# A change to a kernel

A Trainium2 kernel in raw Bass. Each change is traced through the code before it is run; then its result is given, and at the end why.

## The kernel

This version passes the check below. Parts that the changes do not touch are left out, as marked.

~~~python
from contextlib import ExitStack
import numpy as np
import concourse.bass as bass
from concourse import mybir
F32 = mybir.dt.float32
F32R = mybir.dt.float32r
ALU = mybir.AluOpType
ACT = mybir.ActivationFunctionType
AX = mybir.AxisListType
P = 128
D = 256
KT = D // P
EPS = 1e-5
CHUNK = 512
def stage_identity(nc, ident):
    with ExitStack() as ctx:
        cleared = ctx.enter_context(nc.semaphore("ident_cleared"))
        block = ctx.enter_context(nc.Block())
        @block.gpsimd
        def _(pool):
            nc.gpsimd.memset(ident[:, :], 0.0).then_inc(cleared, 1)
            pool.wait_ge(cleared, 1)
            nc.gpsimd.affine_select(out=ident[:, :], in_=ident[:, :], compare_op=ALU.not_equal, fill=1.0, base=0,
# ... lines 24 to 116 stand in the diff
        rec = ctx.enter_context(nc.sbuf_tensor("factor_records", [P, pairs, 8, D], F32R))
        turned = ctx.enter_context(nc.psum_tensor("factor_turned", [P, 2, CHUNK], F32))
        factors_in = ctx.enter_context(nc.semaphore("factors_in"))
        nat_high = ctx.enter_context(nc.semaphore("nat_high"))
        nat_low = ctx.enter_context(nc.semaphore("nat_low"))
        turned_done = ctx.enter_context(nc.semaphore("factor_turned_done"))
        turned_high = ctx.enter_context(nc.semaphore("factor_turned_high"))
        turned_low = ctx.enter_context(nc.semaphore("factor_turned_low"))
        stored = ctx.enter_context(nc.semaphore("factors_stored"))
        block = ctx.enter_context(nc.Block())
        @block.sync
        def _(sp):
            for i, f in enumerate((u, v)):
                sp.dma_start(nat[i][:, :, :], f.rearrange("(c p) d -> p c d", p=P)).then_inc(factors_in, 16)
            for c in range(pairs):
                sp.wait_ge(nat_low, c + 1)
                sp.wait_ge(turned_low, c + 1)
                sp.dma_start(packed[c], rec[:, c, :, :].rearrange("p r d -> p (r d)").bitcast(F32)).then_inc(stored, 16)
            sp.wait_ge(stored, 16 * pairs)
        @block.tensor
        def _(pe):
            pe.wait_ge(factors_in, 32)
            for c in range(pairs):
                if c >= 2:
                    pe.wait_ge(turned_low, c - 1)
                for i in range(2):
                    for k in range(KT):
                        last = nc.tensor.transpose(turned[:, c % 2, i * D + k * P:i * D + (k + 1) * P],
                                                   nat[i][:, c, k * P:(k + 1) * P], ident[:, :])
                last.then_inc(turned_done, 1)
        @block.scalar
        def _(act):
            act.wait_ge(factors_in, 32)
            for c in range(pairs):
                for i in range(2):
                    last = nc.scalar.activation(rec[:, c, 4 + 2 * i, :], nat[i][:, c, :], ACT.Copy)
                    last.then_inc(nat_high, 1)
                act.wait_ge(turned_done, c + 1)
                nc.scalar.activation(rec[:, c, 0:3:2, :], turned[:, c % 2, :].rearrange("p (i d) -> p i d", i=2),
                                     ACT.Copy).then_inc(turned_high, 1)
        @block.vector
        def _(dve):
            dve.wait_ge(factors_in, 32)
            for c in range(pairs):
                dve.wait_ge(nat_high, 2 * c + 2)
                nc.vector.tensor_tensor(rec[:, c, 5, :], nat[0][:, c, :], rec[:, c, 4, :].bitcast(F32), ALU.subtract)
                nc.vector.tensor_tensor(rec[:, c, 7, :], nat[1][:, c, :], rec[:, c, 6, :].bitcast(F32),
                                        ALU.subtract).then_inc(nat_low, 1)
                dve.wait_ge(turned_high, c + 1)
                nc.vector.tensor_tensor(rec[:, c, 1:4:2, :], turned[:, c % 2, :].rearrange("p (i d) -> p i d", i=2),
                                        rec[:, c, 0:3:2, :].bitcast(F32), ALU.subtract).then_inc(turned_low, 1)
def stage_pairs(nc, x, x1, zh, zl, packed, ident, waited, batches, seq, pairs):
    SCALE = 0.03125
    R = 64
# ... lines 171 to 175 left out
    with ExitStack() as ctx:
        def sb(n, shape, dt):
            return ctx.enter_context(nc.sbuf_tensor(n, shape, dt))
        def sem(n):
            return ctx.enter_context(nc.semaphore(n))
# ... lines 181 to 191 left out
        f_ps = ctx.enter_context(nc.psum_tensor("f_ps", [P, 2, 2, CHUNK], F32))
        acc = ctx.enter_context(nc.psum_tensor("acc", [P, 2, CHUNK], F32))
        misc = ctx.enter_context(nc.psum_tensor("misc", [P, 2, CHUNK], F32))
# ... lines 195 to 209 left out
        block = ctx.enter_context(nc.Block())
# ... lines 211 to 216 left out
        def _(sp):
# ... lines 218 to 221 left out
            def stacks(slot, turn):
# ... lines 223 to 226 left out
                for part in (v_high, v_low):
                    sp.dma_start(part[slot][R:P, 0, :].bitcast(F32),
                                 part[slot][0:R, 0, :].bitcast(F32)).then_inc(v_moved, 16)
                    sp.dma_start(part[slot][0:R, 1, :].bitcast(F32),
                                 part[slot][R:P, 1, :].bitcast(F32)).then_inc(v_moved, 16)
# ... lines 232 to 243 left out
        def _(pool):
            nc.gpsimd.memset(msg_high[:, :, :].bitcast(F32), 0.0).then_inc(primed, 1)
            nc.gpsimd.memset(msg_low[:, :, :].bitcast(F32), 0.0).then_inc(msg_low_ready, 2)
            with pool.Fori(0, batches, 1) as b:
                pool.dma_start(total[:, :, :], x_b[bass.ds(b, 1)].rearrange("o p t d -> (o p) t d")).then_inc(x_in, 16)
                pool.wait_ge(misc_read, (b * pairs + pairs) * JOBS + NEW + 4)
                pool.sem_inc(waited, 1)
                pool.dma_start(x1_b[bass.ds(b, 1)].rearrange("o p t d -> (o p) t d"), total[:, :, :]).then_inc(x1_out, 16)
                pool.wait_ge(x1_out, b * 16 + 16)
        @block.tensor
        def _(pe):
            def f_step(par, s):
                kind, blk, chunk = s // 16, s % 16 // 2, s % 2
                rows = slice(blk * P, (blk + 1) * P)
# ... lines 258 to 352 left out
        def _(act):
            def msg_split(c, turn):
                act.wait_ge(acc_ready, turn * 4 + c + 1)
                kind, chunk = c // 2, c % 2
                nc.scalar.activation(msg_high[:, kind, chunk * CHUNK:(chunk + 1) * CHUNK], acc[:, chunk, :],
                                     ACT.Copy, scale=SCALE).then_inc(msg_high_ready, 1)
# ... lines 359 to 377 left out
        def _(dve):
            def low(c, turn):
# ... lines 380 to 382 left out
                nc.vector.scalar_tensor_tensor(msg_low[:, kind, cols], acc[:, chunk, :], SCALE,
                                               msg_high[:, kind, cols].bitcast(F32), ALU.mult,
                                               ALU.subtract).then_inc(msg_low_ready, 1)
            def keep_proj(p, count):
                which, chunk = p // 2, p % 2
                dve.wait_ge(misc_ready, count + 1)
                nc.vector.tensor_scalar(proj[:, which, chunk * CHUNK:(chunk + 1) * CHUNK], misc[:, p % 2, :], SCALE,
                                        None, ALU.mult).then_inc(misc_read, 1)
            def split(slot, which, turn, count):
# ... lines 392 to 395 left out
                for h in range(2):
                    rows = slice(h * R, (h + 1) * R)
                    nc.vector.tensor_copy(high[rows, h, :], proj[rows, which, :]).then_inc(split_high, 1)
                dve.wait_ge(split_high, turn * 4 + 2 * which + 2)
                for h in range(2):
                    rows = slice(h * R, (h + 1) * R)
# ... lines 402 to 410 left out
            def add_g(g, count):
                dve.wait_ge(misc_ready, count + 1)
                part = total[:, 2 * g:2 * g + 2, :]
                nc.vector.tensor_tensor(part, misc[:, g % 2, :].rearrange("p (j d) -> p j d", j=2), part,
                                        ALU.add).then_inc(misc_read, 1)
# ... lines 416 to 446 left out
HD = 16
BIG = -1.0e37
def stage_qkv(nc, zh, zl, wq, wk, wv, qk_high, qk_low, v_aug, ident, ntok):
    CH = ntok // CHUNK
    HIGH0, LOW0 = 6, 4
    with ExitStack() as ctx:
        def sb(n, shape, dt):
            return ctx.enter_context(nc.sbuf_tensor("qkv_" + n, shape, dt))
        def sem(n):
            return ctx.enter_context(nc.semaphore("qkv_" + n))
# ... lines 457 to 467 left out
        turned, v_ready, stored = sem("turned"), sem("v_ready"), sem("stored")
        block = ctx.enter_context(nc.Block())
        @block.sync
        def _(sp):
            sp.sem_inc(stored, 16)
            for i, w in enumerate((wq, wk, wv)):
                sp.dma_start(raw[:, i, :, :], w.rearrange("(k p) n -> p k n", p=P)).then_inc(w_in, 16)
            with sp.Fori(0, CH // 2, 1) as half:
                c0 = half * 2
                for par in range(2):
                    c = c0 + par
                    sp.wait_ge(low_ready, LOW0 + c * 4 + 4)
                    for dst, src in ((qk_high, high[par]), (qk_low, low[par])):
                        sp.dma_start(dst.rearrange("(j p) n -> p j n", p=P)[:, :, bass.ds(c * CHUNK, CHUNK)],
                                     src[:, :, :].bitcast(F32)).then_inc(stored, 16)
                    sp.wait_ge(v_ready, 1 + c * 2 + 2)
                    sp.dma_start(v_aug.rearrange("(t p) n -> p t n", p=P)[:, bass.ds(c * 4, 4), :],
                                 v_rows[par][:, :, :, :].rearrange("p t h e -> p t (h e)")).then_inc(stored, 16)
            sp.wait_ge(stored, 16 + 48 * CH)
        @block.gpsimd
        def _(pool):
            for i in range(2):
                nc.gpsimd.memset(v_rows[i][:, :, :, HD:], 1.0).then_inc(ones_set, 1)
        @block.tensor
        def _(pe):
            pe.sem_inc(turned, 1)
            pe.wait_ge(w_split, 3)
            with pe.Fori(0, CH, 1) as c:
# ... lines 496 to 509 left out
                for ct in range(2):
# ... lines 511 to 513 left out
                    last.then_inc(turned, 1)
        @block.scalar
        def _(act):
            act.sem_inc(high_ready, HIGH0)
            act.wait_ge(w_in, 48)
            for i in range(3):
                nc.scalar.activation(w_high[:, i, :, :], raw[:, i, :, :], ACT.Copy).then_inc(w_rounded, 1)
            with act.Fori(0, CH // 2, 1) as half:
                c0 = half * 2
                for par in range(2):
                    c = c0 + par
                    act.wait_ge(turned, 1 + c * 2)
                    for j in range(2):
                        act.wait_ge(proj_ready, c * 6 + j + 1)
                        nc.scalar.activation(v_t[:, j, :], ps[:, j, :], ACT.Copy).then_inc(high_ready, 1)
                    act.wait_ge(stored, 16 + c0 * 48)
                    for j in range(4):
                        act.wait_ge(proj_ready, c * 6 + j + 3)
                        nc.scalar.activation(high[par][:, j, :], ps[:, j + 2, :], ACT.Copy,
                                             scale=(HD ** -0.5 if j < 2 else 1.0)).then_inc(high_ready, 1)
        @block.vector
        def _(dve):
            dve.sem_inc(low_ready, LOW0)
            dve.sem_inc(v_ready, 1)
            for i in range(3):
                dve.wait_ge(w_rounded, i + 1)
                nc.vector.tensor_tensor(w_low[:, i, :, :], raw[:, i, :, :], w_high[:, i, :, :].bitcast(F32),
                                        ALU.subtract).then_inc(w_split, 1)
# ... lines 542 to 557 left out
def stage_attention(nc, qk_high, qk_low, v_aug, o_raw, ident, waited, batches, seq):
# ... lines 559 to 569 left out
    AHEAD = 2
    PER = NU // NG
    EARLY = 4
    with ExitStack() as ctx:
        def sb(n, shape, dt):
            return ctx.enter_context(nc.sbuf_tensor("att_" + n, shape, dt))
        def sem(n):
            return ctx.enter_context(nc.semaphore("att_" + n))
# ... lines 578 to 594 left out
        block = ctx.enter_context(nc.Block())
        O_READY0, O_KEPT0 = 4, 2
        @block.sync
        def _(sp):
            def load(slot, turn):
                b, hq = turn // HQ, turn % HQ
                if isinstance(turn, int):
                    b = b % batches
                    def rows(d, base):
                        return d[base + hq * 64:base + hq * 64 + 64, b * seq:(b + 1) * seq]
                    v_src = v_aug[b * seq:(b + 1) * seq, hq * P:(hq + 1) * P]
                else:
                    b = b % batches
                    def rows(d, base):
# ... lines 609 to 641 left out
        def _(pool):
            nc.gpsimd.memset(mask[:, :], 0.0).then_inc(mask_set, 1)
            pool.wait_ge(mask_set, 1)
            nc.gpsimd.affine_select(out=mask[:, CHUNK - P:], in_=mask[:, CHUNK - P:], compare_op=ALU.is_ge, fill=BIG,
                                    base=0, pattern=[[-1, P]], channel_multiplier=1).then_inc(mask_set, 1)
            pool.wait_ge(mask_set, 2)
            for i in range(2, SLOTS):
                nc.gpsimd.memset(q_stack[i][:, :, :].bitcast(F32), 0.0).then_inc(set_up[i], 1)
                pool.wait_ge(set_up[i], 1)
                nc.gpsimd.memset(k_stack[i][96:97, :, :].bitcast(F32), 1.0).then_inc(set_up[i], 1)
                pool.wait_ge(set_up[i], 2)
            with pool.Fori(0, TURNS, 1) as turn:
                for g in DIAG:
                    kb = GROUPS[g][0]
                    pool.wait_ge(exp_ready, turn * (2 * NG) + 2 * g + 2)
                    pool.sem_inc(waited, 1)
                    part = probs[:, g % (AHEAD + 1), :, kb % 4 * P:kb % 4 * P + P]
                    nc.gpsimd.affine_select(out=part, in_=part, compare_op=ALU.is_ge, fill=0.0, base=0,
                                            pattern=[[0, 4], [1, P]], channel_multiplier=-1).then_inc(sel_ready, 1)
# ... lines 661 to 772 left out
        def _(dve):
# ... lines 774 to 788 left out
            def negate(par, turn, before):
# ... lines 790 to 795 left out
                nc.vector.tensor_scalar(top_t[:, :], s_ps[0:4 * NB, 0, 0:P], -1.0, None,
                                        ALU.mult).then_inc(max_done, 1)
# ... lines 798 to 811 left out
def stage_router(nc, zh, zl, router, weights, ident, ntok):
    T = ntok // P
    CH = ntok // CHUNK
    E = EXPERTS
    with ExitStack() as ctx:
        def sb(n, shape, dt=F32):
            return ctx.enter_context(nc.sbuf_tensor("router_" + n, shape, dt))
        def sem(n):
            return ctx.enter_context(nc.semaphore("router_" + n))
# ... lines 821 to 835 left out
        turned, step, less_ready, expo_ready = sem("turned"), sem("step"), sem("less_ready"), sem("expo_ready")
        block = ctx.enter_context(nc.Block())
        @block.sync
        def _(sp):
            sp.dma_start(raw[:, :, :], router.rearrange("(k p) e -> p k e", p=P)).then_inc(w_in, 16)
        @block.tensor
        def _(pe):
            pe.wait_ge(step, 2)
            for c in range(CH):
                if c >= 2:
                    pe.wait_ge(kept, c - 1)
                n = 0
                for k in range(KT):
                    for w, z in ((w_high, zh), (w_high, zl), (w_low, zh)):
                        last = nc.tensor.matmul(ps[0:E, c % 2, :], w[:, k, :], z[:, k, c * CHUNK:(c + 1) * CHUNK],
                                                start=(n == 0), stop=(n == 5))
                        n += 1
                last.then_inc(logits_ready, 1)
            pe.wait_ge(kept, CH)
            for t in range(T):
                last = nc.tensor.transpose(lg[:, t, :], logits_t[:, t * P:(t + 1) * P], ident[0:E, 0:E])
            last.then_inc(turned, 1)
        @block.scalar
        def _(act):
            for c in range(CH):
                act.wait_ge(logits_ready, c + 1)
                nc.scalar.activation(logits_t[:, c * CHUNK:(c + 1) * CHUNK], ps[0:E, c % 2, :],
                                     ACT.Copy).then_inc(kept, 1)
            act.wait_ge(less_ready, 1)
            nc.scalar.activation(expo[:, :, :], less[:, :, :], ACT.Exp).then_inc(expo_ready, 1)
        @block.vector
        def _(dve):
# ... lines 868 to 877 left out
            dve.wait_ge(turned, 1)
            link(nc.vector.tensor_reduce(top[:, :, :].rearrange("p t o -> p (t o)"), lg[:, :, :], AX.X, ALU.max))
            nc.vector.tensor_tensor(less[:, :, :], lg[:, :, :], wide(top[:, :, :]), ALU.subtract).then_inc(less_ready, 1)
# ... lines 881 to 894 left out
def stage_experts(nc, zh, zl, ew1, ew2, ew3, weights, norm_w, x1, out, waited, ntok):
# ... lines 896 to 901 left out
    with ExitStack() as ctx:
        def sb(n, shape, dt=F32):
            return ctx.enter_context(nc.sbuf_tensor("moe_" + n, shape, dt))
        def sem(n):
            return ctx.enter_context(nc.semaphore("moe_" + n))
# ... lines 907 to 928 left out
        row_in, rows_in, summed, ms_done, rms_done = sem("row_in"), sem("rows_in"), sem("summed"), sem("ms_done"), sem("rms_done")
        inv_done, scaled, finished, stored = (
            sem("inv_done"), sem("scaled"), sem("finished"), sem("stored"))
        block = ctx.enter_context(nc.Block())
        sources = (ew1, ew3, ew2)
        @block.sync
        def _(sp):
# ... lines 936 to 939 left out
            sp.sem_inc(stored, 16)
# ... lines 941 to 944 left out
            def rows(d, q):
                return d.rearrange("(t p) d -> p t d", p=P)[:, bass.ds(q * ROWS, ROWS), :]
            sp.dma_start(w_row[:, :], norm_w.rearrange("(o d) -> o d", o=1).broadcast_to([P, D])).then_inc(row_in, 16)
            sp.dma_start(x1_in[:, :, :], rows(x1, 0)).then_inc(rows_in, 16)
            with sp.Fori(0, INNER, 1) as q:
                sp.wait_ge(finished, (q + 1) * ROWS)
                sp.sem_inc(waited, 1)
                sp.dma_start(rows(out, q), res[:, :, :]).then_inc(stored, 16)
                sp.dma_start(x1_in[:, :, :], rows(x1, (q + 1) % INNER)).then_inc(rows_in, 16)
                sp.wait_ge(stored, 16 + q * 16 + 16)
                sp.sem_inc(waited, 1)
            sp.wait_ge(rows_in, 16 * (INNER + 1))
        @block.gpsimd
        def _(pool):
            def split(slot, e):
                pool.wait_ge(raw_in, e * 48 + 48)
                pool.sem_inc(waited, 1)
                nc.gpsimd.tensor_copy(w_high[slot][:, :, :, :], raw[:, :, :, :]).then_inc(w_rounded, 1)
                pool.wait_ge(w_rounded, e + 1)
                nc.gpsimd.tensor_tensor(w_low[slot][:, :, :, :], raw[:, :, :, :], w_high[slot][:, :, :, :].bitcast(F32),
                                        ALU.subtract).then_inc(w_ready, 1)
            split(0, 0)
            split(1, 1)
            with pool.Fori(0, EXPERTS // 2 - 1, 1) as half:
                for par in range(2):
                    pool.wait_ge(down_ready, (half * 2 + par + 1) * (2 * INNER))
                    split(par, half * 2 + par + 2)
# ... lines 972 to 1006 left out
        def _(act):
# ... lines 1008 to 1016 left out
            def root(turn):
                act.wait_ge(ms_done, turn - LAST)
                nc.scalar.activation(rms[:, :], ms[:, :], ACT.Sqrt).then_inc(rms_done, 1)
# ... lines 1020 to 1037 left out
        def _(dve):
            def low(j, turn):
                dve.wait_ge(high_done, turn * 4 + j + 1)
                nc.vector.tensor_tensor(g_low[:, j, :], gate[:, j % 2, :], g_high[:, j, :].bitcast(F32),
                                        ALU.subtract).then_inc(low_done, 1)
            def gated(turn):
                for j in range(4):
                    dve.wait_ge(low_done, 1 + turn * 4 + max(j - 1, 0))
                    dve.wait_ge(silu_done, turn * 4 + j + 1)
                    nc.vector.tensor_tensor(gate[:, j % 2, :], up[:, j % 2, 1, :], silu[:, j % 2, :],
                                            ALU.mult).then_inc(gate_done, 1)
# ... lines 1049 to 1051 left out
            def add(turn):
                dve.wait_ge(added, 1 + turn * ROWS)
                for c in range(2):
                    dve.wait_ge(down_ready, turn * 2 + c + 1)
                    for i in range(TILES):
                        tile = turn % INNER * ROWS + c * TILES + i
                        part = moe[:, bass.ds(tile, 1), :].rearrange("p o d -> p (o d)")
                        by = weights[:, bass.ds(tile, 1), bass.ds(turn // INNER, 1)].rearrange("p o e -> p (o e)")
                        nc.vector.scalar_tensor_tensor(part, down[:, c, i, :], by, part, ALU.mult,
                                                       ALU.add).then_inc(added, 1)
            def mean_squares(turn):
                dve.wait_ge(summed, (turn - LAST) * ROWS)
                nc.vector.tensor_scalar(ms[:, :], sums[:, :], 1.0 / D, EPS, ALU.mult, ALU.add).then_inc(ms_done, 1)
            def invert(turn):
                dve.wait_ge(rms_done, turn - LAST)
                nc.vector.reciprocal(inv[:, :], rms[:, :]).then_inc(inv_done, 1)
            def finish(turn):
                q = turn - LAST
                dve.wait_ge(rows_in, q * 16)
                dve.wait_ge(stored, 16 + q * 16 - 16)
                dve.wait_ge(inv_done, q)
                for i in range(ROWS):
                    tile = (turn - 1) % INNER * ROWS + i
                    nc.vector.scalar_tensor_tensor(res[:, i, :].rearrange("p (o d) -> p o d", o=1),
                                                   moe[:, bass.ds(tile, 1), :], inv[:, i:i + 1],
                                                   w_row[:, :].rearrange("p (o d) -> p o d", o=1),
                                                   ALU.mult, ALU.mult).then_inc(scaled, 1)
                for i in range(ROWS):
                    dve.wait_ge(scaled, (q - 1) * ROWS + i + 1)
                    nc.vector.tensor_tensor(res[:, i, :], res[:, i, :], x1_in[:, i, :], ALU.add).then_inc(finished, 1)
# ... lines 1082 to 1089 left out
            with dve.Fori(LAST + 1, LAST + INNER, 1) as turn:
                gated(turn)
                mean_squares(turn)
                add(turn)
# ... lines 1094 to 1098 left out
def stage_attention_out(nc, o_raw, z_rows, wo, norm_w, hh, hl, h_out, ident, batches, seq):
    ntok = batches * seq
    T = ntok // P
    HQ = HEADS // 4
    with ExitStack() as ctx:
        def sb(n, shape, dt=F32):
            return ctx.enter_context(nc.sbuf_tensor("ao_" + n, shape, dt))
        def sem(n):
            return ctx.enter_context(nc.semaphore("ao_" + n))
        raw = sb("raw", [P, KT, D])
        w_high = sb("w_high", [P, KT, D], F32R)
        w_low = sb("w_low", [P, KT, D], F32R)
# ... lines 1111 to 1113 left out
        o_high = sb("o_high", [P, 2, KT, P], F32R)
        o_low = sb("o_low", [P, 2, KT, P], F32R)
# ... lines 1116 to 1120 left out
        scaled = sb("scaled", [P, 2, D])
        h = sb("h", [P, 4, D])
        t1 = ctx.enter_context(nc.psum_tensor("ao_t1", [P, 2, CHUNK], F32))
        t2 = ctx.enter_context(nc.psum_tensor("ao_t2", [P, 1, CHUNK], F32))
        prod = ctx.enter_context(nc.psum_tensor("ao_prod", [P, 3, CHUNK], F32))
        t3 = ctx.enter_context(nc.psum_tensor("ao_t3", [P, 2, CHUNK], F32))
# ... lines 1127 to 1130 left out
        scaled_done, h_done, t3_ready = sem("scaled_done"), sem("h_done"), sem("t3_ready")
        h_high_done, h_low_done = sem("h_high_done"), sem("h_low_done")
        stored = [sem(f"stored{i}") for i in range(4)]
        z_in = [sem(f"z_in{i}") for i in range(2)]
        z = sb("z", [P, 2, 4, D])
        block = ctx.enter_context(nc.Block())
        @block.sync
        def _(sp):
            def load_z(c):
                sp.dma_start(z[:, c % 2, :, :], z_rows.rearrange("(t p) d -> p t d", p=P)[:, 4 * c:4 * c + 4, :]
                             ).then_inc(z_in[c % 2], 16)
            sp.dma_start(raw[:, :, :], wo.rearrange("(k p) n -> p k n", p=P)).then_inc(w_in, 16)
            sp.dma_start(w_row[:, :], norm_w.rearrange("(o d) -> o d", o=1).broadcast_to([P, D])).then_inc(w_in, 16)
            load_z(0)
            load_z(1)
            for t in range(T):
                sp.wait_ge(h_done, t + 1)
                if t % 4 == 3 and t + 4 < T - 1:
                    load_z(t // 4 + 2)
                sp.dma_start(h_out[t * P:(t + 1) * P, :], h[:, t % 4, :]).then_inc(stored[t % 4], 16)
            for i in range(4):
                sp.wait_ge(stored[i], 16 * (T // 4))
        @block.tensor
        def _(pe):
            def turn_heads(t):
# ... lines 1156 to 1158 left out
                for hq in range(HQ):
                    last = nc.tensor.transpose(t1[:, t % 2, hq * P:(hq + 1) * P],
                                               o_raw[:, t * P // seq * HQ + hq, at:at + P], ident[:, :])
                last.then_inc(t1_ready, 1)
            def turn_rows(t):
# ... lines 1164 to 1166 left out
                for k in range(KT):
                    last = nc.tensor.transpose(t2[:, 0, k * P:(k + 1) * P], o_rows[:, t % 2, k * P:(k + 1) * P],
                                               ident[:, :])
                last.then_inc(t2_ready, 1)
            def product(t):
                pe.wait_ge(o_low_done, t + 1)
                if t >= 3:
                    pe.wait_ge(scaled_done, t - 2)
                n = 0
                for k in range(KT):
# ... lines 1177 to 1181 left out
            def turn_h(t):
                pe.wait_ge(h_done, t + 1)
                if t >= 2:
                    pe.wait_ge(h_low_done, t - 1)
                for k in range(KT):
                    last = nc.tensor.transpose(t3[:, t % 2, k * P:(k + 1) * P], h[:, t % 4, k * P:(k + 1) * P],
                                               ident[:, :])
                last.then_inc(t3_ready, 1)
            pe.wait_ge(w_split, 1)
            for t in range(T + 5):
                if t < T:
                    turn_heads(t)
                if 0 <= t - 1 < T:
                    turn_rows(t - 1)
                if 0 <= t - 2 < T:
                    product(t - 2)
                if 0 <= t - 4 < T:
                    turn_h(t - 4)
        @block.scalar
        def _(act):
            act.wait_ge(w_in, 32)
            nc.scalar.activation(w_high[:, :, :], raw[:, :, :], ACT.Copy).then_inc(w_rounded, 1)
            for t in range(T + 5):
                if 0 <= t - 1 < T:
                    u = t - 1
                    act.wait_ge(t2_ready, u + 1)
                    if u >= 2:
                        act.wait_ge(prod_ready, u - 1)
                    nc.scalar.activation(o_high[:, u % 2, :, :], t2[:, 0, 0:D].rearrange("p (k c) -> p k c", k=KT),
                                         ACT.Copy).then_inc(o_high_done, 1)
                if 0 <= t - 2 < T:
                    u = t - 2
                    act.wait_ge(prod_ready, u + 1)
                    if u >= 2:
                        act.wait_ge(sums_done, u - 1)
                    nc.scalar.activation(squares[:, u % 2, :], prod[:, u % 3, 0:D], ACT.Square,
                                         accum_out=sums[:, u % 4, :]).then_inc(sums_done, 1)
                if 0 <= t - 3 < T:
                    u = t - 3
                    act.wait_ge(ms_done, u + 1)
                    nc.scalar.activation(rms[:, u % 4, :], ms[:, u % 4, :], ACT.Sqrt).then_inc(rms_done, 1)
                if 0 <= t - 4 < T:
                    u = t - 4
                    act.wait_ge(t3_ready, u + 1)
# ... lines 1226 to 1231 stand in the diff
            nc.vector.tensor_tensor(w_low[:, :, :], raw[:, :, :], w_high[:, :, :].bitcast(F32),
                                    ALU.subtract).then_inc(w_split, 1)
            for t in range(T + 5):
                if t < T:
                    dve.wait_ge(t1_ready, t + 1)
                    heads = t1[:, t % 2, :].rearrange("p (h e) -> p h e", e=2 * HD)
                    nc.vector.reciprocal(share[:, t % 2, :, :], heads[:, :, HD:HD + 1]).then_inc(share_done, 1)
                    dve.wait_ge(share_done, t + 1)
                    if t >= 2:
                        dve.wait_ge(t2_ready, t - 1)
                    nc.vector.tensor_tensor(o_rows[:, t % 2, :].rearrange("p (h e) -> p h e", e=HD), heads[:, :, 0:HD],
                                            share[:, t % 2, :, :].broadcast_to([P, HEADS, HD]),
                                            ALU.mult).then_inc(rows_done, 1)
                if 0 <= t - 1 < T:
                    u = t - 1
                    dve.wait_ge(o_high_done, u + 1)
                    nc.vector.tensor_tensor(o_low[:, u % 2, :, :], t2[:, 0, 0:D].rearrange("p (k c) -> p k c", k=KT),
                                            o_high[:, u % 2, :, :].bitcast(F32), ALU.subtract).then_inc(o_low_done, 1)
                if 0 <= t - 2 < T:
                    u = t - 2
                    dve.wait_ge(sums_done, u + 1)
                    nc.vector.tensor_scalar(ms[:, u % 4, :], sums[:, u % 4, :], 1.0 / D, EPS, ALU.mult,
                                            ALU.add).then_inc(ms_done, 1)
                if 0 <= t - 3 < T:
                    u = t - 3
# ... lines 1257 to 1271 stand in the diff
                    nc.vector.tensor_tensor(hl[:, :, u * P:(u + 1) * P],
                                            t3[:, u % 2, 0:D].rearrange("p (k c) -> p k c", k=KT),
                                            hh[:, :, u * P:(u + 1) * P].bitcast(F32), ALU.subtract).then_inc(h_low_done, 1)
def stage_ffn(nc, hh, hl, w1, w2, w3, norm_w, extras, out, waited, ntok):
    CH = ntok // CHUNK
    FT = w1.shape[1] // P
    TILES = CHUNK // P
    AHEAD = 2
    with ExitStack() as ctx:
        def sb(n, shape, dt=F32):
            return ctx.enter_context(nc.sbuf_tensor("ffn_" + n, shape, dt))
        def sem(n):
            return ctx.enter_context(nc.semaphore("ffn_" + n))
        SIZE = KT * FT * P
        raw = sb("raw", [P, 3, SIZE])
        w_high = sb("w_high", [P, 3, SIZE], F32R)
        w_low = sb("w_low", [P, 3, SIZE], F32R)
        silu = sb("silu", [P, 2, CHUNK])
        gate = sb("gate", [P, 2, CHUNK])
        g_high = sb("g_high", [P, 4, CHUNK], F32R)
        g_low = sb("g_low", [P, 4, CHUNK], F32R)
        w_row = sb("w_row", [P, D])
        extra_in = sb("extra_in", [P, len(extras), TILES, D])
# ... lines 1295 to 1301 left out
        up = ctx.enter_context(nc.psum_tensor("ffn_up", [P, 2, 2, CHUNK], F32))
        down = ctx.enter_context(nc.psum_tensor("ffn_down", [P, TILES, CHUNK], F32))
# ... lines 1304 to 1310 left out
        adding, finished, stored = sem("adding"), sem("finished"), sem("stored")
        block = ctx.enter_context(nc.Block())
        out_t = out.rearrange("(t p) d -> p t d", p=P)
        @block.sync
        def _(sp):
# ... lines 1316 to 1320 left out
            for i, w in enumerate((w1, w3, w2)):
                sp.dma_start(raw[:, i, :].rearrange("p (k n) -> p k n", n=w.shape[1]),
# ... lines 1323 to 1325 left out
            with sp.Fori(0, CH, 1) as c:
                sp.wait_ge(finished, (c + 1) * TILES)
                sp.sem_inc(waited, 1)
                sp.dma_start(out_t[:, bass.ds(c * TILES, TILES), :], res[:, :, :]).then_inc(stored, 16)
                load_extras((c + 1) % CH)
                sp.wait_ge(stored, c * 16 + 16)
# ... lines 1332 to 1334 left out
        def _(pe):
            def up_job(c, f):
# ... lines 1337 to 1341 left out
                for which in range(2):
                    m = 0
                    for k in range(KT):
# ... lines 1345 to 1374 left out
        def _(act):
# ... lines 1376 to 1388 left out
            def root(c):
                act.wait_ge(ms_done, c)
                nc.scalar.activation(rms[:, :], ms[:, :], ACT.Sqrt).then_inc(rms_done, 1)
            def chunk(c):
                for f in range(FT):
                    activate(c, f + AHEAD)
                    high(c, f + AHEAD - 1)
                    if not isinstance(c, int):
                        if f == 0:
                            square_sums(c)
                        if f == 2:
                            root(c)
# ... lines 1401 to 1413 left out
        def _(dve):
            def gated(c, f):
# ... lines 1416 to 1419 left out
                nc.vector.tensor_tensor(gate[:, f % 2, :], up[:, f % 2, 1, :], silu[:, f % 2, :],
                                        ALU.mult).then_inc(gate_done, 1)
            def low(c, f):
                dve.wait_ge(high_done, c * FT + f + 1)
                nc.vector.tensor_tensor(g_low[:, f % 4, :], gate[:, f % 2, :], g_high[:, f % 4, :].bitcast(F32),
                                        ALU.subtract).then_inc(low_done, 1)
# ... lines 1426 to 1428 left out
            def mean_squares(c):
                dve.wait_ge(summed, c * TILES)
                nc.vector.tensor_scalar(ms[:, :], sums[:, :], 1.0 / D, EPS, ALU.mult, ALU.add).then_inc(ms_done, 1)
            def invert(c):
                dve.wait_ge(rms_done, c)
                nc.vector.reciprocal(inv[:, :], rms[:, :]).then_inc(inv_done, 1)
                dve.wait_ge(extras_in, c * (16 * len(extras)))
                if not (isinstance(c, int) and c == 1):
                    dve.wait_ge(stored, (c - 1) * 16 if isinstance(c, int) else c * 16 - 16)
                dve.wait_ge(inv_done, c)
            def finish(c, i):
                nc.vector.scalar_tensor_tensor(res[:, i, :], kept[:, i, :], inv[:, i:i + 1],
                                               w_row[:, :], ALU.mult, ALU.mult).then_inc(adding, 1)
# ... lines 1442 to 1458 left out
            for i in range(3):
                dve.wait_ge(w_rounded, i + 1)
                nc.vector.tensor_tensor(w_low[:, i, :], raw[:, i, :], w_high[:, i, :].bitcast(F32),
                                        ALU.subtract).then_inc(w_ready, 1)
# ... lines 1463 to 1475 left out
def seq_preln(nc, x, u, v, wq, wk, wv, wo, w1, w2, w3, attn_w, ff_w, moe_w, router, ew1, ew2, ew3, out):
    batches, seq, _ = x.shape
# ... lines 1478 to 1482 left out
        return nc.dram_tensor(name, shape, F32, kind="Internal").ap()
# ... lines 1484 to 1491 left out
    with ExitStack() as whole:
        ident = whole.enter_context(nc.sbuf_tensor("ident", [P, P], F32))
        waited = whole.enter_context(nc.semaphore("waited"))
        stage_identity(nc, ident)
        with ExitStack() as ctx:
# ... lines 1497 to 1500 left out
            stage_pairs(nc, x, x1, zh, zl, packed, ident, waited, batches, seq, pairs)
# ... lines 1502 to 1511 left out
        with ExitStack() as ctx:
            o_raw = ctx.enter_context(nc.sbuf_tensor("o_raw", [P, batches * (HEADS // 4), seq], F32))
            stage_attention(nc, qk_high, qk_low, v_aug, o_raw, ident, waited, batches, seq)
# ... lines 1515 to 1529 left out
        args.append(nc.dram_tensor(name, a.shape, mybir.dt.from_np(a.dtype), kind="ExternalInput").ap())
# ... lines 1531 to 1534 left out
~~~

## The check

Each version is built for the chip and then run in the instruction-level simulator with its race detector on. The run must end, and the outputs must be finite and agree with the reference within bounds. A version can fail by a data race, a semaphore race, a deadlock, NaN or inf, wrong values, a read of memory that it has not written, or a refusal by the build. The simulator fills memory that was never written with NaN and refuses most reads of bytes that still belong to an earlier tile.

## Change 1, to the kernel above

~~~diff
--- before.py
+++ after.py
@@ -24,93 +24,123 @@
                                     pattern=[[-1, P]], channel_multiplier=1)
 def stage_layernorm(nc, name, src, zh, zl, z_keep, ident, ntok):
     tiles = ntok // P
+    PARTS = 8
+    per = tiles // PARTS
+    groups = per // 2
+    BANKS = 4
     with ExitStack() as ctx:
-        rows = ctx.enter_context(nc.sbuf_tensor(name + "_rows", [P, tiles, D], F32))
-        stats = ctx.enter_context(nc.sbuf_tensor(name + "_stats", [P, tiles, 6], F32))
-        mean_var = ctx.enter_context(nc.sbuf_tensor(name + "_mean_var", [P, tiles, 2], F32))
-        var_eps = ctx.enter_context(nc.sbuf_tensor(name + "_var_eps", [P, tiles], F32))
-        std = ctx.enter_context(nc.sbuf_tensor(name + "_std", [P, tiles], F32))
-        rstd = ctx.enter_context(nc.sbuf_tensor(name + "_rstd", [P, tiles], F32))
-        slots = 4 if z_keep is None else tiles
-        z = ctx.enter_context(nc.sbuf_tensor(name + "_z", [P, slots, D], F32))
-        turned = ctx.enter_context(nc.psum_tensor(name + "_turned", [P, 2, CHUNK], F32))
-        parts = 4
-        rows_in = [ctx.enter_context(nc.semaphore(f"{name}_rows_in{c}")) for c in range(parts)]
-        stats_done = ctx.enter_context(nc.semaphore(name + "_stats_done"))
-        std_done = ctx.enter_context(nc.semaphore(name + "_std_done"))
-        z_done = ctx.enter_context(nc.semaphore(name + "_z_done"))
-        z_kept = None if z_keep is None else ctx.enter_context(nc.semaphore(name + "_z_kept"))
-        turned_done = ctx.enter_context(nc.semaphore(name + "_turned_done"))
-        zh_done = ctx.enter_context(nc.semaphore(name + "_zh_done"))
-        zl_done = ctx.enter_context(nc.semaphore(name + "_zl_done"))
+        def sb(n, shape):
+            return ctx.enter_context(nc.sbuf_tensor(name + "_" + n, shape, F32))
+        def sem(n):
+            return ctx.enter_context(nc.semaphore(name + "_" + n))
+        rows = sb("rows", [P, tiles, D])
+        stats = sb("stats", [P, tiles, 6])
+        mean_var = sb("mean_var", [P, tiles, 2])
+        var_eps = sb("var_eps", [P, tiles])
+        std = sb("std", [P, tiles])
+        rstd = sb("rstd", [P, tiles])
+        shift = sb("shift", [P, tiles])
+        slots = 8 if z_keep is None else tiles
+        z = sb("z", [P, slots, D])
+        turned = ctx.enter_context(nc.psum_tensor(name + "_turned", [P, BANKS, CHUNK], F32))
+        rows_in = [sem(f"rows_in{c % 2}") for c in range(2)]
+        stats_done, vars_done, std_done, rstd_done = sem("stats_done"), sem("vars_done"), sem("std_done"), sem("rstd_done")
+        z_done, turned_done, zh_done, zl_done = sem("z_done"), sem("turned_done"), sem("zh_done"), sem("zl_done")
+        z_kept = None if z_keep is None else sem("z_kept")
         block = ctx.enter_context(nc.Block())
         src_t = src.rearrange("(t p) d -> p t d", p=P)
-        per = tiles // parts
         @block.sync
         def _(sp):
-            for c in range(parts):
+            for c in range(PARTS):
+                if c >= 2:
+                    sp.wait_ge(vars_done, c - 1)
                 sp.dma_start(rows[:, c * per:(c + 1) * per, :],
-                             src_t[:, c * per:(c + 1) * per, :]).then_inc(rows_in[c], 16)
+                             src_t[:, c * per:(c + 1) * per, :]).then_inc(rows_in[c % 2], 16)
             if z_keep is not None:
                 keep_t = z_keep.rearrange("(t p) d -> p t d", p=P)
-                for c in range(parts):
+                for c in range(PARTS):
                     sp.wait_ge(z_done, (c + 1) * per)
                     sp.dma_start(keep_t[:, c * per:(c + 1) * per, :], z[:, c * per:(c + 1) * per, :]
                                  ).then_inc(z_kept, 16)
-                sp.wait_ge(z_kept, 16 * parts)
-        def z_slot(t):
-            return z[:, t % slots, :]
+                sp.wait_ge(z_kept, 16 * PARTS)
         @block.vector
         def _(dve):
-            for t in range(tiles):
-                if t % per == 0:
-                    dve.wait_ge(rows_in[t // per], 16)
-                nc.vector.bn_stats(stats[:, t, :], rows[:, t, :]).then_inc(stats_done, 1)
-            for t in range(tiles):
-                dve.wait_ge(stats_done, t + 1)
-                nc.vector.bn_aggr(mean_var[:, t, :], stats[:, t, :]).then_inc(stats_done, 1)
-            dve.wait_ge(stats_done, 2 * tiles)
-            nc.vector.tensor_scalar(var_eps[:, :], mean_var[:, :, 1], EPS, None, ALU.add).then_inc(stats_done, 1)
-            dve.wait_ge(std_done, 1)
-            nc.vector.reciprocal(rstd[:, :], std[:, :]).then_inc(std_done, 1)
-            dve.wait_ge(std_done, 2)
+            def statistics(c):
+                part = slice(c * per, (c + 1) * per)
+                dve.wait_ge(rows_in[c % 2], 16 * (c // 2 + 1))
+                for t in range(c * per, (c + 1) * per):
+                    nc.vector.bn_stats(stats[:, t, :], rows[:, t, :]).then_inc(stats_done, 1)
+                for t in range(c * per, (c + 1) * per):
+                    dve.wait_ge(stats_done, c * (2 * per) + t - c * per + 1)
+                    nc.vector.bn_aggr(mean_var[:, t, :], stats[:, t, :]).then_inc(stats_done, 1)
+                dve.wait_ge(stats_done, (c + 1) * 2 * per)
+                nc.vector.tensor_scalar(var_eps[:, part], mean_var[:, part, 1], EPS, None, ALU.add).then_inc(vars_done, 1)
+            def scales(c):
+                part = slice(c * per, (c + 1) * per)
+                dve.wait_ge(std_done, c + 1)
+                nc.vector.reciprocal(rstd[:, part], std[:, part]).then_inc(rstd_done, 1)
+                dve.wait_ge(rstd_done, 2 * c + 1)
+                nc.vector.scalar_tensor_tensor(shift[:, part], mean_var[:, part, 0], -1.0, rstd[:, part], ALU.mult,
+                                               ALU.mult).then_inc(rstd_done, 1)
             def low_part(g):
                 dve.wait_ge(zh_done, g + 1)
                 col = 2 * g * P
                 nc.vector.tensor_tensor(zl[:, :, col:col + 2 * P],
-                                        turned[:, g % 2, :].rearrange("p (k c) -> p k c", k=KT),
+                                        turned[:, g % BANKS, :].rearrange("p (k c) -> p k c", k=KT),
                                         zh[:, :, col:col + 2 * P].bitcast(F32),
                                         ALU.subtract).then_inc(zl_done, 1)
-            for g in range(tiles // 2):
-                for t in (2 * g, 2 * g + 1):
-                    if z_keep is None and g >= 2:
-                        dve.wait_ge(turned_done, g - 1)
-                    nc.vector.tensor_scalar(z_slot(t), rows[:, t, :], mean_var[:, t, 0:1], rstd[:, t:t + 1],
-                                            ALU.subtract, ALU.mult).then_inc(z_done, 1)
-                if g >= 1:
-                    low_part(g - 1)
-            low_part(tiles // 2 - 1)
+            statistics(0)
+            scales(0)
+            statistics(1)
+            scales(1)
+            for c in range(PARTS):
+                if c + 2 < PARTS:
+                    statistics(c + 2)
+                for i in range(groups):
+                    low_part(c * groups + i)
+                    if i == 0 and c + 2 < PARTS:
+                        scales(c + 2)
         @block.tensor
         def _(pe):
             for g in range(tiles // 2):
                 pe.wait_ge(z_done, 2 * g + 2)
-                if g >= 2:
-                    pe.wait_ge(zl_done, g - 1)
+                if g >= BANKS:
+                    pe.wait_ge(zl_done, g - BANKS + 1)
                 for j in range(2):
                     for k in range(KT):
-                        last = nc.tensor.transpose(turned[:, g % 2, k * 2 * P + j * P:k * 2 * P + (j + 1) * P],
-                                                   z_slot(2 * g + j)[:, k * P:(k + 1) * P], ident[:, :])
+                        last = nc.tensor.transpose(turned[:, g % BANKS, k * 2 * P + j * P:k * 2 * P + (j + 1) * P],
+                                                   z[:, (2 * g + j) % slots, k * P:(k + 1) * P], ident[:, :])
                 last.then_inc(turned_done, 1)
         @block.scalar
         def _(act):
-            act.wait_ge(stats_done, 2 * tiles + 1)
-            nc.scalar.activation(std[:, :], var_eps[:, :], ACT.Sqrt).then_inc(std_done, 1)
-            for g in range(tiles // 2):
+            def root(c):
+                part = slice(c * per, (c + 1) * per)
+                act.wait_ge(vars_done, c + 1)
+                nc.scalar.activation(std[:, part], var_eps[:, part], ACT.Sqrt).then_inc(std_done, 1)
+            def normalize(g):
+                if slots < tiles and 2 * g >= slots:
+                    act.wait_ge(turned_done, g - slots // 2 + 1)
+                for t in (2 * g, 2 * g + 1):
+                    nc.scalar.activation(z[:, t % slots, :], rows[:, t, :], ACT.Identity, bias=shift[:, t:t + 1],
+                                         scale=rstd[:, t:t + 1]).then_inc(z_done, 1)
+            def high_part(g):
                 act.wait_ge(turned_done, g + 1)
                 col = 2 * g * P
                 nc.scalar.activation(zh[:, :, col:col + 2 * P],
-                                     turned[:, g % 2, :].rearrange("p (k c) -> p k c", k=KT),
+                                     turned[:, g % BANKS, :].rearrange("p (k c) -> p k c", k=KT),
                                      ACT.Copy).then_inc(zh_done, 1)
+            root(0)
+            root(1)
+            for c in range(PARTS):
+                act.wait_ge(rstd_done, 2 * c + 2)
+                for i in range(groups):
+                    g = c * groups + i
+                    normalize(g)
+                    if i == 0 and c + 2 < PARTS:
+                        root(c + 2)
+                    if g >= 1:
+                        high_part(g - 1)
+            high_part(tiles // 2 - 1)
 def stage_factors(nc, u, v, ident, packed, pairs):
     with ExitStack() as ctx:
         nat = [ctx.enter_context(nc.sbuf_tensor(f"factor{i}", [P, pairs, D], F32)) for i in range(2)]
@@ -1226,6 +1256,19 @@
                     nc.scalar.activation(hh[:, :, u * P:(u + 1) * P],
                                          t3[:, u % 2, 0:D].rearrange("p (k c) -> p k c", k=KT),
                                          ACT.Copy).then_inc(h_high_done, 1)
+        @block.gpsimd
+        def _(pool):
+            for u in range(T):
+                pool.wait_ge(scaled_done, u + 1)
+                if u >= 4:
+                    pool.wait_ge(stored[u % 4], 16 * (u // 4))
+                    pool.wait_ge(t3_ready, u - 3)
+                if u % 4 == 0:
+                    pool.wait_ge(z_in[u // 4 % 2], 16 * (u // 8 + 1))
+                if u >= 1:
+                    pool.wait_ge(h_done, u)
+                nc.gpsimd.tensor_tensor(h[:, u % 4, :], scaled[:, u % 2, :], z[:, u // 4 % 2, u % 4, :],
+                                        ALU.add).then_inc(h_done, 1)
         @block.vector
         def _(dve):
             dve.wait_ge(w_rounded, 1)
@@ -1257,15 +1300,10 @@
                     dve.wait_ge(rms_done, u + 1)
                     nc.vector.reciprocal(inv[:, u % 4, :], rms[:, u % 4, :]).then_inc(inv_done, 1)
                     dve.wait_ge(inv_done, u + 1)
+                    if u >= 2:
+                        dve.wait_ge(h_done, u - 1)
                     nc.vector.scalar_tensor_tensor(scaled[:, u % 2, :], prod[:, u % 3, 0:D], inv[:, u % 4, :],
                                                    w_row[:, :], ALU.mult, ALU.mult).then_inc(scaled_done, 1)
-                    dve.wait_ge(scaled_done, u + 1)
-                    if u >= 4:
-                        dve.wait_ge(stored[u % 4], 16 * (u // 4))
-                        dve.wait_ge(t3_ready, u - 3)
-                    if u % 4 == 0:
-                        dve.wait_ge(z_in[u // 4 % 2], 16 * (u // 8 + 1))
-                    nc.vector.tensor_tensor(h[:, u % 4, :], scaled[:, u % 2, :], z[:, u // 4 % 2, u % 4, :], ALU.add).then_inc(h_done, 1)
                 if 0 <= t - 4 < T:
                     u = t - 4
                     dve.wait_ge(h_high_done, u + 1)
~~~

### Trace

1. The diff, hunk by hunk.
 - `stage_layernorm` constants: `PARTS = 8`, `per = tiles // PARTS`, `groups = per // 2`, `BANKS = 4`. New buffer `shift`. `turned` grows from 2 to 4 PSUM banks, and `slots` from 4 to 8.
 - Semaphores: `rows_in` becomes two shared by parity. `vars_done` and `rstd_done` are new.
 - `sync`: 8 loads, throttled by `vars_done`. 8 stores of `z`.
 - `vector`: `statistics`, `scales` and `low_part` interleaved. Normalization leaves this engine.
 - `tensor`: bank `g % BANKS`, wait `zl_done >= g - 3`.
 - `scalar`: `root`, `normalize`, `high_part` interleaved.
 - `stage_attention_out`: the add into `h` moves from `vector` to a new `gpsimd` block, with its waits. `vector` gains `h_done >= u - 1`.

2. Sizes. `ntok` is set in left-out lines. `s // 16, s % 16 // 2, s % 2` gives 8 row blocks and 2 chunks of 512, so `seq` is 1024 and `tiles` is 8 × `batches`. The batch count is not printed. Four batches would give tiles = 32, per = 4, groups = 2; two would give groups = 1. Loops below use groups = 2 and are then generalized.

3. Loads. `sp.wait_ge(vars_done, c - 1)` precedes load c >= 2, signalled on `rows_in[c % 2]`. Could two loads in flight share one semaphore, the mixing that the Trainium skill's DMA page warns of? Load 2 uses `rows_in[0]` and needs `vars_done >= 1`, which follows `statistics(0)`, which waited for `rows_in[0] >= 16`. Load 4 needs `vars_done >= 3`, after the wait for 32. One load at a time per semaphore, and every load has its own columns of `rows`.

4. Counts in `statistics(c)`. Eight `stats_done` increments per part when per = 4: four `bn_stats`, four `bn_aggr`. For c = 1, the aggregations wait for 9 to 12, and the end waits for 16 = (1+1)·2·4. All increments come from the one strictly FIFO vector queue. The counts agree.

5. `scales(c)`. `std_done >= c + 1`, then reciprocal brings `rstd_done` to 2c + 1, which is awaited, then `shift` = -mean·rstd brings it to 2c + 2. `normalize` computes `Identity(rows·rstd + shift)`, equal to (x − mean)·rstd, after `act.wait_ge(rstd_done, 2 * c + 2)`. Both `[P, 1]` operands are written in SBUF before that. The algebra holds.

6. Slots and banks. With 8 slots, group g = 4 reuses group 0's slots after `turned_done >= 1`. At g = 15: `turned_done >= 12`, covering group 11. On PE, g = 4 writes bank 0 after `zl_done >= 1`, and `low_part(0)` itself waited for `zh_done >= 1`, so both readers of bank 0 are finished. ACT and DVE read one bank in turn, not together. No PSUM collision arises. Four banks fit, since the other stages allocate PSUM inside their own contexts.

7. Queue order in the scalar block. Does the interleaving of `root` and `high_part` agree with the vector block's order? ACT, groups = 2:
 - `root(0)` needs `vars_done >= 1`; `root(1)` needs 2.
 - c = 0, i = 0: `normalize(0)`, then `root(2)`, needing `vars_done >= 3`; no `high_part` because g = 0.
 - c = 0, i = 1: `normalize(1)`, `high_part(0)`, bringing `zh_done` to 1.
 - c = 1, i = 0: `rstd_done >= 4`, `normalize(2)`, then `root(3)`, needing `vars_done >= 4`, and only after it `high_part(1)`, bringing `zh_done` to 2.

8. DVE over the same stretch:
 - `statistics(0)`, `scales(0)`, `statistics(1)`, `scales(1)`: `vars_done` is 2, `rstd_done` 4.
 - c = 0: `statistics(2)` brings `vars_done` to 3, which frees `root(2)`. `low_part(0)` waits for `zh_done >= 1`, which `high_part(0)` gives. `scales(2)` waits for `std_done >= 3`, given by `root(2)`. Then `low_part(1)` waits for `zh_done >= 2`.
 - c = 1: `statistics(3)` would bring `vars_done` to 4, but it stands behind `low_part(1)`.

9. Closing the loop. `low_part(1)` needs `high_part(1)`. That stands on ACT behind `root(3)`, at the line `if i == 0 and c + 2 < PARTS: root(c + 2)` placed before `if g >= 1: high_part(g - 1)`. `root(3)` waits for `vars_done >= 4`, whose fourth increment only `statistics(3)` makes. `statistics(3)` is issued on DVE after `low_part(1)`. Can another increment meet either wait? `vars_done` is incremented only in `statistics`, `zh_done` only in `high_part`. Each of these queues is in order, and a wait blocks what follows. The cycle is complete.

10. Does the batch count change this? For any groups >= 1, the last low part of c = 0 is `low_part(groups - 1)`, and its `high_part(groups - 1)` runs on ACT at g = groups, that is c = 1, i = 0, behind `root(3)`. With groups = 1: `low_part(0)` waits for `high_part(0)`, behind `root(3)`, behind `statistics(3)`, behind `low_part(0)`. The same cycle. `c = 0` escapes only because `statistics(2)` comes before the first low part and g = 0 has no high part. A batch count with groups = 0 would leave tiles unnormalized and PE waiting for `z_done`, another hang.

11. The `gpsimd` add. `pool.wait_ge(scaled_done, u + 1)` orders the read of `scaled`, and the store, transpose and `z_in` waits moved with the add. `h_done >= u` orders successive increments. `dve.wait_ge(h_done, u - 1)` for u = 2 waits for add 0 before `scaled[:, 0]` is rewritten. All three operands are SBUF, so the engine may access them. On `vector`, `h_done >= u - 1` depends only on older work: add u − 2 needs `t3_ready >= u - 5` and older stores. No fault is found there.

12. Weighing. Slots, banks, counts and the algebra hold, and the moved add is ordered. The cycle in `stage_layernorm` does not depend on timing: ACT would stop at `root(3)` and DVE at `low_part(groups - 1)`, at the first call of that stage. No race or wrong value is in sight before that. The forecast is a deadlock.

Verdict before the run: it deadlocks (chance of passing: 3 in 100).

### Result

The version deadlocked.

~~~text
DeadlockException: Deadlock detected!
simulate(): machine quiescent with 30 timeline(s) still parked — deadlock:
  core 0 I-148: parked on SemWait { wait: SyncWait { sync_type: semaphore, id: 110, ant_name: Some("ln1_zh_done"), wait_mode: sem_ge_imm, wait_value: Some(2), wait_reg: None }, receive_overhead_ns: 7 }
  core 0 I-290: parked on SemWait { wait: SyncWait { sync_type: semaphore, id: 108, ant_name: Some("ln1_z_done"), wait_mode: sem_ge_imm, wait_value: Some(8), wait_reg: None }, receive_overhead_ns: 29 }
[cut]
~~~

## Trying a fix

Step 9 found this cycle. `ln1_zh_done` awaiting 2 is `low_part(1)` on `vector`; `ln1_z_done` awaiting 8 is `tensor` at g = 3, starved because `root(3)` stops `scalar` after `normalize(2)`. The message is cut. `high_part(g - 1)` must precede `root(c + 2)`.

~~~diff
--- before.py
+++ after.py
@@ -137,8 +137,8 @@
                     g = c * groups + i
                     normalize(g)
+                    if g >= 1:
+                        high_part(g - 1)
                     if i == 0 and c + 2 < PARTS:
                         root(c + 2)
-                    if g >= 1:
-                        high_part(g - 1)
             high_part(tiles // 2 - 1)
 def stage_factors(nc, u, v, ident, packed, pairs):
~~~

`high_part(1)` now needs only `turned_done` 2, so `low_part(1)` passes and `statistics(3)` frees `root(3)`. Each later part repeats this order, and `scales(c + 2)` precedes the `rstd_done` wait that needs it. No count or buffer changes. The remaining risk is a hidden fault in the moved `gpsimd` add or in left-out lines; its printed waits look complete, so a pass is likely. Chance of passing: 88 in 100.

The patched version passed the check.

The pass confirms that the reordered lines end the deadlock; the patched version was not run on a chip. The patch cures the fault and gives up only the early issue of `root(c + 2)`. The cause ties `ln1_z_done` 8 to `tensor`, which the code bears out: where `z_keep` is given, the store of part 1 waits for 8 too, but it stands on `sync` behind load 5, which waits for `vars_done >= 4`. "must precede" is too strong: `statistics(3)` before `low_part(1)` would also break the cycle.

## Why change 1 failed

The rule is the code's own waits on in-order queues; the Trainium skill's PSUM page states that ScalarE and VectorE queues are strict FIFO. By that, a chip would hang as well (not run). Before the change `vector` finished all statistics ahead of its first `low_part`, and `scalar` took its one root ahead of every `zh` copy, so no root could wait on statistics behind a `low_part`.

The trace in hindsight. The forecast was right, with the true cause. Steps 7 to 9 decided it. The message also settles the open value of `groups` in step 2: the wait of the blocked `low_part(groups - 1)` equals `groups`, so `groups` is 2.

One false step: step 10 says part 0 escapes also because "g = 0 has no high part". What frees `root(2)` is `statistics(2)` standing before the first `low_part` alone; `high_part(0)` too is issued behind `root(2)`.

Step 2 inferred its sizes from the loop arithmetic, as the batch count is not printed. That the moved add of step 11 works is supported by the patched version, which keeps it, though no run tested it alone.

To carry over. When a change interleaves pipelined work on in-order queues, write the queues' orders side by side, past the first part and until the pattern repeats. Check that no wait stands ahead of a signal, on its own queue, that another engine needs before it can make the awaited increment.
